# A change to a kernel

A Trainium2 kernel in raw Bass. Each change is traced through the code before it is run; then its result is given, and at the end why.

## The inputs

From the reference program:

~~~python
kernel_name = 'mk_decoder_preln_d1_seqx_r8_c8e0a4'
~~~

The reference program's inputs, by name, type and shape:

~~~text
x: float32 [32, 128, 128]
ctx_768: float32 [32, 128, 96]
L0_attn_Wh: float32 [128, 128]
L0_attn_bh: float32 [128]
L0_attn_Wq: float32 [128, 128]
L0_attn_bq: float32 [128]
L0_attn_Wk: float32 [128, 128]
L0_attn_bk: float32 [128]
L0_attn_Wv: float32 [128, 128]
L0_attn_bv: float32 [128]
L0_attn_beta: float32 [128]
L0_attn_ln_w: float32 [128]
L0_attn_ln_b: float32 [128]
L0_attn_Wo: float32 [128, 128]
L0_attn_bo: float32 [128]
L0_xattn_Wq: float32 [128, 1024]
L0_xattn_Wk: float32 [96, 1024]
L0_xattn_Wv: float32 [96, 1024]
L0_xattn_Wo: float32 [1024, 128]
L0_xattn_bo: float32 [128]
L0_ffn_gate_w: float32 [128, 8]
L0_ffn_sh_gate: float32 [128, 256]
L0_ffn_sh_up: float32 [128, 256]
L0_ffn_sh_down: float32 [256, 128]
L0_ffn_rt_gate: float32 [8, 128, 256]
L0_ffn_rt_up: float32 [8, 128, 256]
L0_ffn_rt_down: float32 [8, 256, 128]
~~~

## The kernel

This version passes the check below. Parts that the changes do not touch are left out, as marked.

~~~python
import itertools
from contextlib import ExitStack
import concourse.bass as bass
from concourse import mybir
F32 = mybir.dt.float32
F32R = mybir.dt.float32r
BF16 = mybir.dt.bfloat16
I32 = mybir.dt.int32
ALU = mybir.AluOpType
ACT = mybir.ActivationFunctionType
AX = mybir.AxisListType
P = 128
class Ring:
    def __init__(self, banks, ready, emptied):
        self.banks, self.ready, self.emptied = banks, ready, emptied
# ... lines 16 to 24 left out
    def made(self, name):
        return self.ready, self.index[name] + 1
# ... lines 27 to 37 left out
def decoder_layer(nc, x, ctx_in, Wh, bh, Wq, bq, Wk, bk, Wv, bv, beta, ln_w, ln_b, Wo, bo,
                  XWq, XWk, XWv, XWo, Xbo, gate_w, sh_gate, sh_up, sh_down, rt_gate, rt_up, rt_down,
                  r_scratch, routed, out):
    B, S, D = x.shape
    DE = ctx_in.shape[2]
    INNER = XWq.shape[1]
    DH = 64
    XH = INNER // DH
    AH = 16
    E, _, I = rt_gate.shape
    GB = 4
    NG = B // GB
    NC = 4
    NK = INNER // P
# ... lines 52 to 54 left out
    ROW = 2 * D + 1
# ... lines 56 to 62 left out
    with ctx:
# ... lines 64 to 76 left out
        b_hkv = sb("b_hkv", [P, 3 * D])
        beta_bc = sb("beta_bc", [P, D])
# ... lines 79 to 82 left out
        xwq_hi = sb("xwq_hi", [P, INNER], F32R)
        xwq_lo = sb("xwq_lo", [P, INNER], F32R)
        xwk_hi = sb("xwk_hi", [DE, INNER], F32R)
        xwk_lo = sb("xwk_lo", [DE, INNER], F32R)
        xwv_hi = sb("xwv_hi", [DE, INNER], F32R)
        xwv_lo = sb("xwv_lo", [DE, INNER], F32R)
# ... lines 89 to 106 left out
        x1 = sb("x1", [P, GB, D])
        stats = sb("stats", [P, 3, GB, 6])
        mv = sb("mv", [P, 3, GB, 2])
        var_eps = sb("var_eps", [P, 3, GB])
        rstd = sb("rstd", [P, 3, GB])
        qT = sb("qT", [P, 2, NK, 2 * S])
        kT = sb("kT", [P, 2, NK, 2 * S])
# ... lines 114 to 120 left out
        gate = sb("gate", [P, E])
# ... lines 122 to 124 left out
        before = sb("before", [P, P], BF16)
# ... lines 126 to 141 left out
        score = sb("score", [P, 2, GB])
        act3 = sb("act3", [P, I // P, GB * S])
        rank = sb("rank", [P, GB, E])
        row_f = sb("row_f", [P, GB])
        row_i = sb("row_i", [P, 2, GB], I32)
        record = sb("record", [P, 2, GB, ROW])
# ... lines 148 to 156 left out
        part = sb("part", [1, E, E])
        tiles_to = sb("tiles_to", [1, E])
        taken = sb("taken", [1, E + 1])
        first = sb("first", [1, E + 1])
# ... lines 161 to 168 left out
        x1n = xn
        x1n_first, gT_first = h3, h3T
        gT = qsT
        raw = x2[:].rearrange("p a b n -> p (a b n)")
        rawkvh, rawq1, rawgu = raw[:, 0:3 * D], raw[:, 3 * D:4 * D], raw[:, 4 * D:4 * D + 2 * I]
        rawq = prob[:, 0, 0:INNER]
        rawk = prob[0:DE, 0, INNER:2 * INNER]
        rawv = prob[0:DE, 1, 0:INNER]
# ... lines 177 to 191 left out
        wb_in = sem("bias_rows_landed")
        wl_in = sem("norm_and_output_rows_landed")
# ... lines 194 to 205 left out
        w_hi = sem("cross_weights_high_part")
        w_lo = sem("cross_weights_low_part")
# ... lines 208 to 214 left out
        x1_in = sem("x1_ready")
# ... lines 216 to 246 left out
        at_ready = sem("activation_turned")
        at_copied = sem("activation_turned_copied")
        dn_ready = sem("down_ready")
        y_done = sem("y_done")
        r1 = Ring(bank[2:6], sem("r1_made"), {"act": sem("r1_emptied_act"), "dve": sem("r1_emptied_dve")})
# ... lines 252 to 258 stand in the diff
        def unit_of_group(g):
            return g + 1 if g else 0
        def units_up_to(g):
            return g + 2
        def whole(u):
            return u >= 2
        PE_S1 = {(0, 2): "turn x", (0, 3): "project first pair", (1, 0): "project second pair",
                 (1, 1): "project q", (1, 2): "k^T v", (1, 3): "q k^T v", (2, 2): "turn gated",
                 (2, 0): "turn context", (2, 3): "output", (3, 2): "turn x1"}
        ACT_S1 = {(0, 2): "copy x^T", (1, 1): "sigmoids", (2, 2): "copy gated^T",
                  (2, 0): "context high", (3, 2): "x1^T high"}
        DVE_S1 = {(0, 0): "stats of x", (0, 1): "x normalised", (0, 2): "x^T low", (0, 3): "first pair", (1, 0): "second pair", (1, 2): "mask",
                  (1, 3): "attention", (2, 0): "gating, first half", (2, 1): "gating, second half",
# ... lines 272 to 288 stand in the diff
        PE_TAIL = {4: ["turn h"], 5: ["logits"], 6: ["gate and up 0"], 7: ["rank"], 8: ["gate and up 1"],
                   10: ["down"]}
        ACT_TAIL = {4: ["copy h^T"], 6: ["score", "tanh 0"], 8: ["tanh 1"]}
        DVE_TAIL = {3: ["normalise"], 4: ["h^T low"], 6: ["route", "activate 0"], 7: ["rows"], 8: ["activate 1"], 10: ["shared"]}
        POOL_TAIL = {2: ["rstd"], 7: ["record"], 10: ["scatter 0"], 11: ["scatter 1"], 12: ["scatter 2"],
                     13: ["scatter 3"]}
        TABLE_STEPS = (8, 9, 11)
        END_STEPS = range(9, 9 + E)
        S1_BANKS = {"turn x": [(0, "dve")], "project first pair": [(1, "dve"), (2, "dve")],
                    "project second pair": [(3, "dve"), (4, "dve")], "project q": [(5, "act")],
                    "k^T v": [(6, "dve"), (7, "dve")], "q k^T v": [(8, "dve"), (9, "dve")],
                    "turn gated": [(10, "act")], "output": [(11, "dve")], "turn context": [(13, "dve")],
                    "turn x1": [(12, "dve")]}
        def s1_banks(u, step):
            if whole(u):
                return S1_BANKS[step]
            if step == "project second pair" or (u, step) == (1, "turn context"):
                return []
            return S1_BANKS[step][:1] if step in ("k^T v", "q k^T v") else S1_BANKS[step]
        F_BANKS = {"turn h": [("h", "dve")], "logits": [("l", "dve")],
                   "gate and up 0": [("g0", "dve"), ("u0", "dve")], "rank": [("k", "dve")],
                   "gate and up 1": [("g1", "dve"), ("u1", "dve")], "down": [("d", "dve")]}
        def qk_of(n, b):
            if n == -4:
                return [("k", 0, b)]
            part = "k" if n % 2 else "q"
# ... lines 315 to 321 stand in the diff
            return 0 <= m < B
        for n in range(FIRST, LAST + 1):
            for b in range(NC):
                if live(n):
                    r1.add(("T", n, b), "act")
# ... lines 327 to 335 left out
                for unit, step in steps_at(PE_S1, S1_AT, n, b):
                    for u, engine in s1_banks(unit, step):
                        r2.add((("s1", unit), u), engine)
# ... lines 339 to 341 left out
        for step in itertools.chain.from_iterable(PE_TAIL.values()):
            for u, engine in F_BANKS[step]:
                r2.add((NG - 1, u), engine)
# ... lines 345 to 348 left out
        gu_bank = [r1.bank(("T", B - 1, NC - 1)), r1.bank(("PV", B - 1, 0))]
# ... lines 350 to 352 left out
        def _(sp):
            def load_x(g):
                sp.dma_start(xin[:, g % 2], x[GB * g:GB * g + GB].rearrange("b s d -> s b d"))\
                    .then_inc(x_in[g % 2], 16)
            def load_ctx(g):
                sp.dma_start(ctx_nat[:], ctx_in[GB * g:GB * g + GB].rearrange("b s d -> s b d"))\
                    .then_inc(c_in, 16)
            bc = lambda v: v.partition_broadcast(P)
            def load_first(half):
                two = slice(2 * half, 2 * half + 2)
# ... lines 363 to 375 stand in the diff
            sp.dma_start(rawv, XWv).then_inc(wx_in[2], 16)
            load_x(1)
            sp.dma_start(xwo[:], XWo.rearrange("(j p) n -> p j n", p=P)).then_inc(xwo_in, 16)
            sp.dma_start(gate[:], gate_w).then_inc(wm_in, 16)
            sp.dma_start(rawgu[:, 0:I], sh_gate).then_inc(wm_in, 16)
            sp.dma_start(rawgu[:, I:], sh_up).then_inc(wm_in, 16)
            sp.dma_start(sh_dn[:], sh_down.rearrange("(k p) n -> p k n", p=P)).then_inc(wm_in, 16)
            sp.wait_ge(consts, CONSTS)
            sp.dma_start(routed[E * REGION:E * REGION + P, :], blank[:]).then_inc(blank_in, 16)
            for g in range(1, NG):
                sp.wait_ge(*r2.made((("s1", unit_of_group(g - 1)), 13)))
                load_ctx(g)
                if g + 1 < NG:
                    sp.wait_ge(x1_in, units_up_to(g - 1))
                    load_x(g + 1)
            sp.wait_ge(s_ready, 4 * B)
            gu_v = rt_gu.rearrange("p (e c) -> p e c", e=E)
            sp.dma_start(gu_v[:, :, 0:I], rt_gate.rearrange("e h i -> h e i")).then_inc(wr_in, 16)
            sp.dma_start(gu_v[:, :, I:], rt_up.rearrange("e h i -> h e i")).then_inc(wr_in, 16)
            sp.dma_start(rt_dn.rearrange("p (k n) -> p k n", n=D),
                         rt_down.rearrange("e (k p) n -> p (e k) n", p=P)).then_inc(wr_in, 16)
            def load_tile(j):
                if j >= RING:
                    sp.wait_ge(out_in[j % RING], 16 * (j // RING))
                half, i = (0, j) if j < ROUND1 else (1, j - ROUND1)
                first_row = sp.value_load(row_tab[0:1, half, i:i + 1], min_val=0, max_val=E * REGION)
                sp.dma_start(rec[:, j % RING, :], routed[bass.ds(first_row, P), :]).then_inc(rec_in[j % RING], 16)
            sp.wait_ge(*r1.made(("T", B - 2, NC - 1)))
            sp.wait_ge(table, TABLE_1)
            sp.wait_ge(routed_in[0], 16 * GB * (NG // 2))
            sp.wait_ge(routed_in[1], 16 * GB * (NG // 2 - 1))
            for j in range(ROUND1):
                if j == EVEN:
                    sp.wait_ge(*r1.made(("T", B - 1, NC - 1)))
                load_tile(j)
            sp.wait_ge(blank_in, 16 * (E + 1))
            sp.wait_ge(routed_in[1], 16 * GB * (NG // 2))
            sp.wait_ge(table, TABLE_2)
# ... lines 414 to 416 left out
        def _(pool):
            def rstd_of(k, u):
                pool.wait_ge(stat_in[k], u + 1)
                of = slice(*UNITS[u][1:])
                nc.gpsimd.tensor_tensor(rstd[:, k, of], var_eps[:, k, of], neg_half[:, of], ALU.pow)\
                    .then_inc(rstd_in[k], 1)
            def normalise(dst, src, k, c, u):
                pool.wait_ge(rstd_in[k], u + 1)
                nc.gpsimd.tensor_tensor(dst, src, spread(mv[:, k, :, 0], 2, D), ALU.subtract).then_inc(centred[c], 1)
                pool.wait_ge(centred[c], u - 1)
                nc.gpsimd.tensor_tensor(dst, dst, spread(rstd[:, k], 2, D), ALU.mult).then_inc(normed[k], 1)
            def s1(u, step):
                g, b0, b1 = UNITS[u]
                of = slice(b0, b1)
                if step == "rstd of x":
                    rstd_of(0, u)
# ... lines 433 to 439 stand in the diff
                    nc.gpsimd.tensor_tensor(hb[:, of], hkv[:, of, 0:D], spread(lnb_bc[:], 1, b1 - b0), ALU.mult)\
                        .then_inc(gate_in, 1)
                if step == "rstd of attention":
                    rstd_of(1, u)
                if step == "rstd of x1":
                    rstd_of(2, u)
                if step == "residual":
                    pool.wait_ge(x1_in, u + 1)
                    nc.gpsimd.tensor_tensor(x1b[:, g % 2, of], x1[:, of], spread(xbo_bc[:], 1, b1 - b0), ALU.add)\
                        .then_inc(x1b_in, 1)
            def ffn(g, step):
                if step == "rstd":
                    pool.wait_ge(x2_in, g + 1)
                    nc.gpsimd.tensor_tensor(rstd3[:], var3[:], neg_half[:], ALU.pow).then_inc(rstd3_in, 1)
                if step == "record":
# ... lines 455 to 457 left out
                    nc.gpsimd.tensor_tensor(record[:, g % 2, :, 0:D], h3[:], spread(score[:, 1], 2, D), ALU.mult)\
                        .then_inc(rec_h, 1)
                    nc.gpsimd.iota(record[:, g % 2, :, 2 * D].bitcast(I32), [[S, GB]], base=GB * S * g,
                                   channel_multiplier=1).then_inc(rec_t, 1)
                if step.startswith("scatter"):
# ... lines 463 to 466 left out
                    for b in range(GB) if step == "scatter" else (int(step[-1]),):
                        pool.indirect_dma_start(
                            routed, bass.IndirectOffsetOnAxis(ap=row_i[:, g % 2, b:b + 1], axis=0),
                            record[:, g % 2, b, :], None).then_inc(routed_in[g % 2], 16)
            def norm_probs(m, c):
                pool.wait_ge(rec_done, 2 * m + c // 2 + 1)
                cols = slice(c * NC * S, (c + 1) * NC * S)
                view = prob[:, m % 2, cols].rearrange("p (h k) -> p h k", k=S)
                nc.gpsimd.tensor_tensor(view, view, spread(rden[:, m % 2, c * NC:(c + 1) * NC], 2, S), ALU.mult)\
# ... lines 476 to 484 left out
            for d in range(D // AH):
                pool.wait_ge(consts, CONSTS_FIRST + 2 + d)
                nc.gpsimd.affine_select(out=hm, in_=hm, compare_op=ALU.not_equal, fill=1.0, base=-AH * d,
                                        pattern=[[0, KVW // AH], [-1, AH]], channel_multiplier=1)\
                    .then_inc(consts, 1)
# ... lines 490 to 509 stand in the diff
            nc.gpsimd.iota(tile_off[:], [[P, ROUND1]], base=0, **ramp).then_inc(consts, 1)
            nc.gpsimd.memset(taken[:], 0.0).then_inc(consts, 1)
            nc.gpsimd.memset(upto[:], 1.0).then_inc(consts, 1)
# ... lines 513 to 519 stand in the diff
                        norm_probs(n, 2)
                        norm_probs(n, 3)
                    if b == 2 and live(n + 1):
# ... lines 523 to 529 stand in the diff
            def write_out(j):
                pool.wait_ge(y_done, j + 1)
                pool.indirect_dma_start(
                    out.rearrange("b s d -> (b s) d"),
                    bass.IndirectOffsetOnAxis(ap=rec[:, j % RING, 2 * D:].bitcast(I32), axis=0),
                    yo[:, j % RING, :], None, bounds_check=TOKENS - 1, oob_is_err=False)\
                    .then_inc(out_in[j % RING], 16)
            for j in range(TILES + 3):
                if 0 <= j - 3 < TILES:
                    write_out(j - 3)
                for step in POOL_TAIL.get(j, ()):
                    ffn(NG - 1, step)
# ... lines 542 to 544 left out
        def _(dve):
# ... lines 546 to 550 left out
            def stats_of(k, src, b0, b1):
                for b in range(b0, b1):
                    last = nc.vector.bn_stats(stats[:, k, b, :], src[:, b, :])
                link(last)
                for b in range(b0, b1):
                    last = nc.vector.bn_aggr(mv[:, k, b, :], stats[:, k, b, :])
                link(last)
                nc.vector.tensor_scalar(var_eps[:, k, b0:b1], mv[:, k, b0:b1, 1], EPS, None, ALU.add)\
                    .then_inc(stat_in[k], 1)
            def normalise_first(dst, src, k, u):
                dve.wait_ge(rstd_in[k], u + 1)
                for b in range(*UNITS[u][1:]):
                    last = nc.vector.tensor_scalar(dst[:, b, :], src[:, b, :], mv[:, k, b, 0:1], rstd[:, k, b:b + 1],
                                                   ALU.subtract, ALU.mult)
                last.then_inc(normed[k], 1)
            def made(ring, name):
                dve.wait_ge(*ring.made(name))
                return ring.bank(name)
            def s1(u, step):
                g, b0, b1 = UNITS[u]
                of, cols = slice(b0, b1), slice(b0 * S, b1 * S)
# ... lines 572 to 580 left out
                if step == "x^T low":
                    ps = made(r2, (name, 0))
                    dve.wait_ge(xT_hi, u + 1)
                    nc.vector.tensor_tensor(xnT_lo[:, cols], ps[:, cols], xnT_hi[:, cols].bitcast(F32), ALU.subtract)\
                        .then_inc(r2.emptied["dve"], 1)
                if step == "first pair" or (step == "second pair" and whole(u)):
                    for i in ((1, 2) if step == "first pair" else (3, 4)):
# ... lines 588 to 590 left out
                        nc.vector.tensor_tensor(hkv[:, b0 + i - 1, 0:3 * D], ps[:, 0:3 * D], b_hkv[:], ALU.add)\
                            .then_inc(r2.emptied["dve"], 1)
                if step == "mask":
                    for i in range((b1 - b0) // 2):
# ... lines 595 to 598 left out
                        last.then_inc(r2.emptied["dve"], 1)
                if step == "attention":
                    for i in range((b1 - b0) // 2):
# ... lines 602 to 610 left out
                        last.then_inc(r2.emptied["dve"], 1)
                    dve.wait_ge(*r2.freed((name, 9 if whole(u) else 8)))
# ... lines 613 to 628 left out
                if step == "x1":
# ... lines 630 to 635 left out
                    nc.vector.tensor_tensor(x1[:, of], t[:, of], spread(bo_bc[:], 1, b1 - b0), ALU.add)\
                        .then_inc(r2.emptied["dve"], 1)
# ... lines 638 to 644 left out
                if step == "context low" and u != 1:
                    ps = made(r2, (name, 13))
                    dve.wait_ge(hi_in[0], g + 1)
                    nc.vector.tensor_tensor(ctxT_lo[:, g % 2], ps[0:DE, :], ctxT_hi[:, g % 2].bitcast(F32),
                                            ALU.subtract).then_inc(r2.emptied["dve"], 1)
                if step == "x1^T low":
                    ps = made(r2, (name, 12))
                    dve.wait_ge(hi_in[1], u + 1)
                    nc.vector.tensor_tensor(xn2T_lo[:, g % 2, cols], ps[:, cols], xn2T_hi[:, g % 2, cols].bitcast(F32),
                                            ALU.subtract).then_inc(r2.emptied["dve"], 1)
            def ffn(g, step):
# ... lines 656 to 661 left out
                if step == "h^T low":
                    ps = made(r2, (g, "h"))
                    dve.wait_ge(h3_hi, g + 1)
                    nc.vector.tensor_tensor(h3T_lo[:], ps[:], h3T_hi[:].bitcast(F32), ALU.subtract)\
                        .then_inc(r2.emptied["dve"], 1)
                if step == "route":
# ... lines 668 to 671 left out
                    nc.vector.tensor_tensor(found[:], lg, spread(top[:], 2, E), ALU.is_equal)\
                        .then_inc(r2.emptied["dve"], 1)
# ... lines 674 to 678 left out
                if step in ("activate 0", "activate 1"):
# ... lines 680 to 682 left out
                    nc.vector.scalar_tensor_tensor(out=act3[:, k, :], in0=act3[:, k, :], scalar=1.0, in1=gps[:],
                                                   op0=ALU.add, op1=ALU.mult).then_inc(r2.emptied["dve"], 1)
                    ups = made(r2, (g, f"u{k}"))
                    dve.wait_ge(*r2.freed((g, f"g{k}")))
                    nc.vector.scalar_tensor_tensor(out=act3[:, k, :], in0=act3[:, k, :], scalar=0.5, in1=ups[:],
                                                   op0=ALU.mult, op1=ALU.mult).then_inc(r2.emptied["dve"], 1)
                if step == "rows":
                    dve.wait_ge(score_t, g + 1)
                    nc.vector.tensor_scalar(score[:, 1, :], score[:, 0, :], 0.5, 0.5, ALU.mult, ALU.add)\
                        .then_inc(score_in, 1)
                    ps = made(r2, (g, "k"))
                    link(nc.vector.tensor_tensor(rank[:], ps[:, 0:GB * E].rearrange("p (b e) -> p b e", e=E),
                                                 spread(next_row[:], 1, GB), ALU.add))
                    nc.vector.tensor_tensor(next_row[:], ps[:, GB * E:GB * E + E], next_row[:], ALU.add)\
                        .then_inc(r2.emptied["dve"], 1)
                    link(nc.vector.tensor_tensor(rank[:], rank[:], onehot[:], ALU.mult))
                    link(nc.vector.tensor_reduce(row_f[:], rank[:], AX.X, ALU.add))
# ... lines 700 to 702 left out
                if step == "shared":
                    ps = made(r2, (g, "d"))
                    if g >= 2:
                        dve.wait_ge(routed_in[g % 2], 16 * GB * (g // 2))
                    nc.vector.tensor_tensor(record[:, g % 2, :, D:2 * D], ps[:].rearrange("p (b n) -> p b n", n=D),
                                            x2[:, g % 2], ALU.add).then_inc(r2.emptied["dve"], 1)
                    dve.wait_ge(*r2.freed((g, "d")))
                    dve.sem_inc(rec_x, 1)
            def row_max(m, c):
                dve.wait_ge(s_ready, NC * m + c + 1)
                nc.vector.tensor_reduce(mneg[:, m % 2, c * NC:(c + 1) * NC],
                                        bank[c % 2][:].rearrange("p (h k) -> p h k", k=S), AX.X, ALU.max,
                                        negate=True).then_inc(max_done, 1)
            def reciprocal(m, j):
                dve.wait_ge(exp_done, NC * m + 2 * j + 2)
# ... lines 718 to 727 stand in the diff
                    .then_inc(r1.emptied["dve"], 1)
            def residual(m):
                g, b = m // GB, m % GB
                ps = made(r1, ("out", m))
                dve.wait_ge(x1b_in, unit_of_pair(m // 2) + 1)
                nc.vector.tensor_tensor(x2[:, g % 2, b, :], ps[:, 0:D], x1b[:, g % 2, b, :], ALU.add)\
                    .then_inc(r1.emptied["dve"], 1)
# ... lines 735 to 744 left out
            def count_tiles(tiles, compare):
                entry(nc.vector.tensor_tensor(over[:], spread(cnt[:], 2, TOKENS // P), steps[:], compare))
                entry(nc.vector.tensor_reduce(ntiles[:], over[:], AX.X, ALU.add))
                entry(nc.vector.tensor_tensor(part[:], spread(ntiles[:], 1, E), upto[:], ALU.mult))
                entry(nc.vector.tensor_reduce(tiles_to[:], part[:], AX.X, ALU.add))
                nc.vector.scalar_tensor_tensor(out=ntiles[:], in0=ntiles[:], scalar=-float(P), in1=stride[:],
                                               op0=ALU.mult, op1=ALU.add)
                entry(nc.vector.tensor_tensor(passed[:, 0:tiles, :], spread(tiles_to[:], 1, tiles),
                                              tile_no[:, 0:tiles, :], ALU.is_le))
            def fill_table(half, tiles):
                entry(nc.vector.tensor_reduce(t_expert[:, 0:tiles], passed[:, 0:tiles, :], AX.X, ALU.add))
                nc.vector.tensor_scalar(exp_tab[:, half, 0:tiles], t_expert[:, 0:tiles], float(E - 1), None, ALU.min)
                entry(nc.vector.tensor_tensor(skipped[:, 0:tiles, :], passed[:, 0:tiles, :],
                                              spread(ntiles[:], 1, tiles), ALU.mult))
                entry(nc.vector.tensor_reduce(t_row[:, 0:tiles], skipped[:, 0:tiles, :], AX.X, ALU.add))
                entry(nc.vector.scalar_tensor_tensor(out=t_row[:, 0:tiles], in0=t_row[:, 0:tiles],
                                                     scalar=first[:, 0:1], in1=tile_off[:, 0:tiles], op0=ALU.add,
# ... lines 762 to 764 left out
            def first_table():
                nc.vector.tensor_copy(first[:, 0:E], region[:])
                nc.vector.memset(first[:, E:], float(E * REGION))
                nc.vector.memset(stride[:], float(REGION))
                entry(nc.vector.scalar_tensor_tensor(out=cnt[:], in0=next_row[0:1, :], scalar=-float(P),
                                                     in1=region[:], op0=ALU.add, op1=ALU.subtract))
# ... lines 771 to 773 left out
                entry(nc.vector.tensor_tensor(cnt[:], taken[:, 1:], taken[:, 0:E], ALU.subtract))
                entry(nc.vector.scalar_tensor_tensor(out=first[:, 0:E], in0=cnt[:], scalar=float(P), in1=region[:],
                                                     op0=ALU.mult, op1=ALU.add))
                entry(nc.vector.tensor_tensor(stride[:], first[:, 1:], first[:, 0:E], ALU.subtract))
                assert entries[0] == TABLE_1
            def second_table(third):
                if third == 0:
                    entry(nc.vector.tensor_copy(tail_i[:], next_row[0:1, :]))
                    assert entries[0] == TAILS
                    entry(nc.vector.tensor_tensor(cnt[:], next_row[0:1, :], first[:, 0:E], ALU.subtract))
# ... lines 784 to 788 left out
            for n in range(FIRST, B):
                for b in range(NC):
# ... lines 791 to 796 left out
                        row_max(n + 1, b + 1)
                    if b % 2 and live(n + 1):
                        empty_v(n + 1, b // 2)
                    for piece in qk_of(n, b):
                        if qk_engine(*piece) == "dve":
# ... lines 802 to 824 stand in the diff
                        s1(u, step)
                        if u == 0 and step == "x normalised":
                            dve.wait_ge(w1_hi, 1)
                            nc.vector.tensor_tensor(wkvh_lo[:], rawkvh, wkvh_hi[:].bitcast(F32), ALU.subtract)
                            nc.vector.tensor_tensor(wq_lo[:], rawq1, wq_hi[:].bitcast(F32), ALU.subtract)\
                                .then_inc(w1_lo, 1)
                    for g, step in steps_at(DVE_F, F_AT, n, b):
                        if g == 0 and step == "route":
                            dve.wait_ge(consts, CONSTS)
                        ffn(g, step)
                    if (n, b) == (B - 2, 3):
                        dve.wait_ge(*r2.freed((NG - 2, "k")))
                        first_table()
            def activate(j):
# ... lines 839 to 842 left out
                nc.vector.scalar_tensor_tensor(out=act4[:, j % 2], in0=tanh4[:, j % 2], scalar=1.0, in1=ps[:, 0:I],
                                               op0=ALU.add, op1=ALU.mult).then_inc(act_half, 1)
                dve.wait_ge(act_half, j + 1)
                nc.vector.scalar_tensor_tensor(out=act4[:, j % 2], in0=act4[:, j % 2], scalar=0.5,
                                               in1=ps[:, I:2 * I], op0=ALU.mult, op1=ALU.mult)\
# ... lines 848 to 854 left out
            for j in range(TILES + 3):
                if 0 <= j - 1 < TILES:
                    activate(j - 1)
                if 0 <= j - 3 < TILES:
                    finish(j - 3)
                if j == 2:
                    residual(B - 1)
                for step in DVE_TAIL.get(j, ()):
                    ffn(NG - 1, step)
                if j in TABLE_STEPS:
                    if j == TABLE_STEPS[0]:
                        dve.wait_ge(*r2.freed((NG - 1, "k")))
                    second_table(TABLE_STEPS.index(j))
        @block.scalar
        def _(act):
            def made(ring, name):
                act.wait_ge(*ring.made(name))
                return ring.bank(name)
            def s1(u, step):
                g, b0, b1 = UNITS[u]
                of, cols = slice(b0, b1), slice(b0 * S, b1 * S)
                name = ("s1", u)
                if step == "copy x^T":
                    nc.scalar.copy(xnT_hi[:, cols], made(r2, (name, 0))[:, cols]).then_inc(xT_hi, 1)
                if step == "sigmoids":
                    ps = made(r2, (name, 5))
                    if u == 0:
                        act.wait_ge(bq_in, 16)
                    nc.scalar.activation(qsT[:, cols], ps[:, cols], ACT.Sigmoid, bias=bq_col[:])\
                        .then_inc(r2.emptied["act"], 1)
# ... lines 885 to 891 stand in the diff
                    nc.scalar.copy(xn2T_hi[:, g % 2, cols], made(r2, (name, 12))[:, cols]).then_inc(hi_in[1], 1)
            def ffn(g, step):
                if step == "copy h^T":
                    nc.scalar.copy(h3T_hi[:], made(r2, (g, "h"))[:])
                    nc.scalar.copy(h3T[:], r2.bank((g, "h"))[:]).then_inc(h3_hi, 1)
                if step == "score":
                    act.wait_ge(top_in, g + 1)
                    nc.scalar.activation(score[:, 0, :], top[:], ACT.Tanh, scale=0.5).then_inc(score_t, 1)
                if step in ("tanh 0", "tanh 1"):
                    k = int(step[-1])
                    ps = made(r2, (g, f"g{k}"))
                    nc.scalar.activation(act3[:, k, :], ps[:], ACT.Tanh, scale=0.5).then_inc(tanh_in, 1)
            def exp_chunk(m, c):
                act.wait_ge(max_done, NC * m + c + 1)
                for i in range(NC):
                    p = c * NC + i
# ... lines 908 to 910 left out
                last.then_inc(exp_done, 1)
            def empty_T(m, c):
                nc.scalar.copy(probT[:, m % 2, c * 512:(c + 1) * 512], made(r1, ("T", m, c))[:])\
                    .then_inc(r1.emptied["act"], 1)
            def empty_PV(m, j):
# ... lines 916 to 925 stand in the diff
                tail = act.value_load(tail_i[0:1, e:e + 1], min_val=e * REGION, max_val=e * REGION + TOKENS)
                act.dma_start(routed[bass.ds(tail, P), :], blank[:]).then_inc(blank_in, 16)
            bc = lambda v: v.partition_broadcast(P)
# ... lines 929 to 938 stand in the diff
            for n in range(FIRST, B):
                for b in range(NC):
                    if (n, b) == (-1, 2):
                        act.wait_ge(wm_in, 16 * 4)
                        nc.scalar.copy(sh_gu_hi[:], rawgu).then_inc(wm_hi, 1)
# ... lines 944 to 952 left out
                        empty_PV(n - 1, 1)
                    for u, step in steps_at(ACT_S1, S1_AT, n, b):
                        s1(u, step)
                    if (n, b) == (FIRST, 3):
                        act.wait_ge(wx_in[0], 16)
# ... lines 958 to 964 stand in the diff
                    for g, step in steps_at(ACT_F, F_AT, n, b):
                        ffn(g, step)
            for j in range(TILES + 3):
                if j < TILES:
                    act.wait_ge(ft_ready, j + 1)
                    nc.scalar.copy(recT[:, j % 2], bank[0][:, 0:P]).then_inc(ft_copied, 1)
# ... lines 971 to 976 left out
                if 0 <= j - 2 < TILES:
# ... lines 978 to 980 left out
                    nc.scalar.copy(act4T[:, j % 2], at_bank[j % 2][:, 0:I]).then_inc(at_copied, 1)
                if j < 2:
                    empty_PV(B - 1, j)
                for step in ACT_TAIL.get(j, ()):
                    ffn(NG - 1, step)
# ... lines 986 to 988 left out
        def _(pe):
# ... lines 990 to 998 left out
            def turned(name, src, b0=0, b1=GB, wide=D):
                ps = claim(r2, name)
                for b in range(b0, b1):
                    last = pe.transpose(ps[0:wide, b * S:(b + 1) * S], src[:, b, 0:wide], ident[:])
                last.then_inc(r2.ready, 1)
            def s1(u, step):
                g, b0, b1 = UNITS[u]
                cols = slice(b0 * S, b1 * S)
                name = ("s1", u)
                if step == "turn x":
                    pe.wait_ge(normed[0], u + 1)
                    turned((name, 0), xn, b0, b1)
                if step == "project first pair" or (step == "project second pair" and whole(u)):
                    pe.wait_ge(*r2.freed((name, 0)))
                    for i in ((1, 2) if step == "project first pair" else (3, 4)):
                        ps = claim(r2, (name, i))
                        b = b0 + i - 1
                        product3(ps[:, 0:3 * D], xnT_hi[:, b * S:(b + 1) * S], xnT_lo[:, b * S:(b + 1) * S], wkvh_hi[:],
                                 wkvh_lo[:]).then_inc(r2.ready, 1)
                if step == "project q":
                    product3(claim(r2, (name, 5))[:, cols], wq_hi[:], wq_lo[:], xnT_hi[:, cols], xnT_lo[:, cols])\
                        .then_inc(r2.ready, 1)
                if step == "k^T v":
                    pe.wait_ge(k_sig, u + 1)
                    for i in range((b1 - b0) // 2):
                        ps = claim(r2, (name, 6 + i))
                        for j in range(2):
                            b = b0 + 2 * i + j
# ... lines 1027 to 1029 left out
                if step == "q k^T v":
                    for i in range((b1 - b0) // 2):
                        ps = claim(r2, (name, 8 + i))
                        pe.wait_ge(*r2.freed((name, 6 + i)))
                        for j in range(2):
                            b = b0 + 2 * i + j
                            last = pe.matmul(ps[:, j * KVW:(j + 1) * KVW], qsT[:, b * S:(b + 1) * S], kvm[:, b, :],
                                             start=True, stop=True)
                        last.then_inc(r2.ready, 1)
                if step == "turn gated":
                    pe.wait_ge(normed[1], u + 1)
                    turned((name, 10), attn, b0, b1)
                if step == "output":
                    ps = claim(r2, (name, 11))
# ... lines 1044 to 1050 stand in the diff
                    last.then_inc(r2.ready, 1)
                if step == "turn context" and u != 1:
                    pe.wait_ge(c_in, 16 * (g + 1))
# ... lines 1054 to 1060 stand in the diff
                    turned((g, "h"), h3)
                if step == "logits":
                    ps = claim(r2, (g, "l"))
                    pe.wait_ge(*r2.freed((g, "h")))
                    if g == 0:
                        pe.wait_ge(wm_lo, 1)
                    for b in range(GB):
                        last = pe.matmul(ps[:, b * E:(b + 1) * E], h3T[:, b * S:(b + 1) * S], gate[:],
                                         start=True, stop=True)
                    last.then_inc(r2.ready, 1)
                if step in ("gate and up 0", "gate and up 1"):
# ... lines 1072 to 1075 left out
                if step == "rank":
# ... lines 1077 to 1088 left out
                if step == "down":
# ... lines 1090 to 1096 left out
            def scores(m, j):
                pair, cols = m // 2, slice((m % 2) * S, (m % 2) * S + S)
                if j == 0 and m % 2 == 0:
                    pe.wait_ge(*r1.freed(("q", pair, 2)))
                    pe.wait_ge(*r1.freed(("q", pair, 3)))
                    if m == 0:
                        pe.wait_ge(*r1.freed(("k", pair, 3)))
                if 2 * m + j > 0:
                    pe.wait_ge(exp_done, NC * m + 2 * j)
                for i in range(4):
                    for half in range(2):
                        rows = slice(DH * half, DH * half + DH)
# ... lines 1109 to 1112 left out
            def turn_probs(m, c):
                ps = claim(r1, ("T", m, c))
                pe.wait_ge(norm_done, NC * m + c + 1)
# ... lines 1116 to 1119 left out
            def prob_v(m, j):
                ps = claim(r1, ("PV", m, j))
                pe.wait_ge(*r1.freed(("v", m, j)))
                pe.wait_ge(*r1.freed(("T", m, 2 * j + 1)))
# ... lines 1124 to 1139 left out
            def make_qk(part, pair, i):
                ps = claim(r1, (part, pair, i))
                g = pair // 2
                cols = slice((pair % 2) * 2 * S, (pair % 2) * 2 * S + 2 * S)
                if i == 0:
                    unit, use = (unit_of_pair(pair), 12) if part == "q" else (unit_of_group(g), 13)
                    pe.wait_ge(*r2.freed((("s1", unit), use)))
                    if pair == 0:
                        pe.wait_ge(w_lo, 1 if part == "k" else 2)
                for c in range(2):
                    w = slice((2 * i + c) * P, (2 * i + c + 1) * P)
                    dst = ps[:, c * 2 * S:(c + 1) * 2 * S]
# ... lines 1152 to 1158 left out
            def make_v(m, half):
                ps = claim(r1, ("v", m, half))
                g, b = m // GB, m % GB
                keys, cols = slice(b * S, (b + 1) * S), slice(half * 512, (half + 1) * 512)
                if m == 0:
                    pe.wait_ge(w_lo, 3)
# ... lines 1165 to 1190 left out
            def expert_of(j):
                half, i = (0, j) if j < ROUND1 else (1, j - ROUND1)
# ... lines 1193 to 1263 left out
~~~

## The check

Each version is built for the chip and then run in the instruction-level simulator with its race detector on. The run must end, and the outputs must be finite and agree with the reference within bounds. A version can fail by a data race, a semaphore race, a deadlock, NaN or inf, wrong values, a read of memory that it has not written, or a refusal by the build. The simulator fills memory that was never written with NaN and refuses most reads of bytes that still belong to an earlier tile. The race detector takes semaphore waits and drains, with what follows from them, as order. Queue order serves between TensorE's matmuls and transposes, except in the row-tile case below; on another engine it does not order a compute instruction's write after an earlier compute instruction's read, whatever the distance. It also counts as data races, when nothing orders them, two engines on one PSUM bank and 32-partition quadrant, reads included; two matmuls from different row tiles of one tiling mode into one bank and quadrant; and two Pool instructions in which different Q7 cores both read or both write the same 16 partitions, the cores being counted from each operand's start partition. A wait on an engine's compute instruction covers its earlier compute instructions. Most reads of SBUF or PSUM bytes last written under another tensor's name are refused, padding included.

## Change 1, to the kernel above

~~~diff
--- before.py
+++ after.py
@@ -252,7 +252,8 @@
         r2 = Ring(bank[6:8], sem("r2_made"), {"act": sem("r2_emptied_act"), "dve": sem("r2_emptied_dve")})
         FIRST, LAST = -6, B
         UNITS = [(0, 0, 2), (0, 2, GB)] + [(g, 0, GB) for g in range(1, NG)]
-        S1_AT = [NC * FIRST, NC * FIRST + 11] + [NC * (GB * g - 6) for g in range(1, NG)]
+        FRONT = NC * FIRST
+        S1_AT = [FRONT, FRONT, -NC] + [NC * (GB * g - 6) for g in range(2, NG)]
         F_AT = [NC * (GB * g + GB) for g in range(NG - 1)]
         def unit_of_pair(pair):
             return pair if pair < 2 else pair // 2 + 1
@@ -272,17 +273,26 @@
                   (2, 1.5): "context low", (2, 3): "x1", (3, 0): "x1 normalised", (3, 2): "x1^T low"}
         POOL_S1 = {(0, 0): "rstd of x", (0, 1): "normalise x", (1, 1): "gate terms",
                    (1, 3): "rstd of attention", (2, 3): "rstd of x1", (3, 0): "normalise x1",
-                   (3, 1): "residual"}
+                   (3, 3): "residual"}
         PE_F = {(1, 3): "turn h", (2, 0): "logits", (2, 1): "gate and up 0", (2, 2): "rank",
-                (4, 1): "gate and up 1", (5, 0): "down"}
-        ACT_F = {(1, 3): "copy h^T", (2, 0): "score", (2, 1): "tanh 0", (4, 1): "tanh 1"}
+                (5, 0): "gate and up 1", (5, 1): "down"}
+        ACT_F = {(1, 3): "copy h^T", (2, 0): "score", (2, 1): "tanh 0", (5, 0): "tanh 1"}
         DVE_F = {(1, 1): "normalise", (1, 3): "h^T low", (2, 0): "route", (2, 1): "activate 0", (2, 2): "rows",
-                 (4, 1): "activate 1", (5, 0): "shared"}
-        POOL_F = {(0, 3): "rstd", (2, 3): "record", (5, 1): "scatter"}
+                 (5, 0): "activate 1", (5, 1): "shared"}
+        POOL_F = {(0, 3): "rstd", (2, 3): "record", (5, 2): "scatter"}
         L6 = F_AT[-1]
-        MOVED = {(NG - 2, "gate and up 1"): L6 + 10, (NG - 2, "tanh 1"): L6 + 10, (NG - 2, "activate 1"): L6 + 10,
-                 (NG - 2, "down"): L6 + 11, (NG - 2, "shared"): L6 + 11, (NG - 2, "scatter"): L6 + 11,
-                 (0, "turn context"): S1_AT[0] + 4, (0, "context high"): S1_AT[0] + 4, (0, "context low"): S1_AT[0] + 5}
+        LATE = {NG - 2: {4: ("normalise",), 5: ("turn h", "copy h^T", "h^T low"), 6: ("logits", "score", "route"),
+                         7: ("gate and up 0", "tanh 0", "activate 0", "rank", "rows"),
+                         8: ("gate and up 1", "tanh 1", "activate 1", "record"), 9: ("down", "shared", "scatter")}}
+        HALF = {0: ("stats of x",), 4: ("x normalised", "turn x", "copy x^T", "x^T low", "project first pair", "first pair"),
+                5: ("project q", "sigmoids"), 8: ("k^T v", "mask"), 9: ("q k^T v",), 10: ("attention",),
+                11: ("gating, first half",), 12: ("gating, second half",),
+                13: ("turn gated", "copy gated^T", "output"), 14: ("x1",), 16: ("x1 normalised",),
+                20: ("turn x1", "x1^T high", "x1^T low")}
+        MOVED = {(NG - 2, step): L6 + beat for beat, steps_ in LATE[NG - 2].items() for step in steps_}
+        MOVED.update({(1, step): FRONT + beat for beat, steps_ in HALF.items() for step in steps_})
+        MOVED.update({(0, "turn context"): FRONT + 4, (0, "context high"): FRONT + 4, (0, "context low"): FRONT + 4,
+                      (2, "turn context"): 0, (2, "context high"): 0, (2, "context low"): 1})
         def steps_at(table_, starts, n, b):
             return [(u, step) for u, a in enumerate(starts) for (slot, beat), step in table_.items()
                     if MOVED.get((u, step), a + NC * slot + int(beat)) == NC * n + b]
@@ -315,7 +325,7 @@
             pair = (n + 3) // 2 if n % 2 else (n + 2) // 2
             if not (part == "k") <= pair < B // 2:
                 return []
-            return [(part, pair, i) for i in (((), (), (0, 1), (2, 3))[b] if n == 0 else (b,))]
+            return [(part, pair, i) for i in (range(4 * (b // 3)) if n == 2 else (b,))]
         def qk_engine(part, pair, i):
             return "act" if i % 2 or (part, pair) == ("k", 0) else "dve"
         def live(m):
@@ -363,13 +373,15 @@
                 sp.dma_start(xin[:, 0, two], x[two].rearrange("b s d -> s b d")).then_inc(x0_in[half], 16)
             load_first(0)
             sp.dma_start(rawq1, Wq).then_inc(w_in, 16)
+            sp.dma_start(b_hkv[:, 0:D], bc(bh)).then_inc(wb_in, 16)
+            sp.dma_start(beta_bc[:], bc(beta)).then_inc(wb_in, 16)
             sp.dma_start(bq_col[:], bq.rearrange("(p o) -> p o", o=1)).then_inc(bq_in, 16)
+            load_first(1)
             sp.dma_start(rawk, XWk).then_inc(wx_in[0], 16)
             load_ctx(0)
             sp.dma_start(lnw_bc[:], bc(ln_w)).then_inc(wl_in, 16)
             sp.dma_start(lnb_bc[:], bc(ln_b)).then_inc(wl_in, 16)
             sp.dma_start(wo[:], Wo).then_inc(wo_in, 16)
-            load_first(1)
             sp.dma_start(rawq, XWq).then_inc(wx_in[1], 16)
             sp.dma_start(bo_bc[:], bc(bo)).then_inc(wl_in, 16)
             sp.dma_start(xbo_bc[:], bc(Xbo)).then_inc(wl_in, 16)
@@ -433,7 +445,7 @@
                 if step == "normalise x" and whole(u):
                     normalise(xn[:], xin[:, g % 2], 0, 0, u)
                 if step == "normalise x1" and whole(u):
-                    normalise(x1n[:], x1[:], 2, 1, u)
+                    normalise(x1n_first[:] if u == 2 else x1n[:], x1[:], 2, 1, u)
                 if step == "gate terms":
                     pool.wait_ge(*r2.freed((("s1", u), 4 if whole(u) else 2)))
                     nc.gpsimd.tensor_tensor(hw[:, of], hkv[:, of, 0:D], spread(lnw_bc[:], 1, b1 - b0), ALU.mult)
@@ -490,20 +502,33 @@
             s1(0, "rstd of x")
             pool.wait_ge(wb_in, 16 * 4)
             nc.gpsimd.tensor_tensor(b_hkv[:, 0:D], b_hkv[:, 0:D], beta_bc[:], ALU.add).then_inc(consts, 1)
+            s1(1, "rstd of x")
+            pool.wait_ge(w_hi, 1)
+            nc.gpsimd.tensor_tensor(xwk_lo[:], rawk, xwk_hi[:].bitcast(F32), ALU.subtract).then_inc(w_lo, 1)
             pool.wait_ge(wl_in, 16 * 4)
             s1(0, "gate terms")
+            s1(1, "gate terms")
+            pool.wait_ge(w_hi, 2)
+            nc.gpsimd.tensor_tensor(xwq_lo[:], rawq, xwq_hi[:].bitcast(F32), ALU.subtract).then_inc(w_lo, 1)
             nc.gpsimd.memset(before[:], 1.0).then_inc(consts, 1)
             pool.wait_ge(consts, CONSTS_S1 + 1)
             nc.gpsimd.affine_select(out=before[:], in_=before[:], compare_op=ALU.is_gt, fill=0.0, base=0,
                                     pattern=[[1, P]], channel_multiplier=-1).then_inc(consts, 1)
             nc.gpsimd.memset(ones16[:], 1.0).then_inc(consts, 1)
             ramp = dict(channel_multiplier=0, allow_small_or_imprecise_dtypes=True)
+            s1(0, "rstd of attention")
+            s1(1, "rstd of attention")
             nc.gpsimd.iota(expert_m[:], [[0, GB], [1, E]], base=-E, **ramp).then_inc(consts, 1)
             nc.gpsimd.iota(next_row[:], [[REGION, E]], base=0, **ramp).then_inc(consts, 1)
             nc.gpsimd.memset(blank[:, 0:2 * D], 0.0).then_inc(consts, 1)
             nc.gpsimd.iota(blank[:, 2 * D:].bitcast(I32), [[0, 1]], base=TOKENS, channel_multiplier=1)\
                 .then_inc(consts, 1)
-            s1(0, "rstd of attention")
+            s1(0, "rstd of x1")
+            s1(0, "residual")
+            pool.wait_ge(w_hi, 3)
+            nc.gpsimd.tensor_tensor(xwv_lo[:], rawv, xwv_hi[:].bitcast(F32), ALU.subtract).then_inc(w_lo, 1)
+            s1(1, "rstd of x1")
+            s1(1, "residual")
             nc.gpsimd.iota(region[:], [[REGION, E]], base=0, **ramp).then_inc(consts, 1)
             nc.gpsimd.iota(steps[:], [[0, E], [P, TOKENS // P]], base=0, **ramp).then_inc(consts, 1)
             nc.gpsimd.iota(tile_no[:], [[1, ROUND1], [0, E]], base=0, **ramp).then_inc(consts, 1)
@@ -513,7 +538,6 @@
             pool.wait_ge(consts, CONSTS - 1)
             nc.gpsimd.affine_select(out=upto[:], in_=upto[:], compare_op=ALU.is_ge, fill=0.0, base=0,
                                     pattern=[[1, E], [-1, E]], channel_multiplier=0).then_inc(consts, 1)
-            EARLY = ("rstd of x", "gate terms", "rstd of attention")
             for n in range(FIRST, B):
                 for b in range(NC):
                     if b == 0 and live(n):
@@ -523,7 +547,7 @@
                         norm_probs(n + 1, 0)
                         norm_probs(n + 1, 1)
                     for u, step in steps_at(POOL_S1, S1_AT, n, b):
-                        if u > 0 or step not in EARLY:
+                        if whole(u):
                             s1(u, step)
                     for g, step in steps_at(POOL_F, F_AT, n, b):
                         ffn(g, step)
@@ -718,10 +742,13 @@
                 cols = slice(8 * j, 8 * j + 8)
                 nc.vector.reciprocal(rden[:, m % 2, cols], den[:, m % 2, cols]).then_inc(rec_done, 1)
             def empty_qk(part, pair, i):
-                ps = made(r1, (part, pair, i))
-                dst = qT if part == "q" else kT
-                nc.vector.tensor_copy(dst[:, pair % 2, 2 * i:2 * i + 2, :],
-                                      ps[:].rearrange("p (k n) -> p k n", k=2)).then_inc(r1.emptied["dve"], 1)
+                src = made(r1, (part, pair, i))[:].rearrange("p (k n) -> p k n", k=2)
+                of = slice(2 * i, 2 * i + 2)
+                if part == "q":
+                    last = nc.vector.tensor_scalar(qT[:, pair % 2, of, :], src, DH ** -0.5, None, ALU.mult)
+                else:
+                    last = nc.vector.tensor_copy(kT[:, pair % 2, of, :], src)
+                last.then_inc(r1.emptied["dve"], 1)
             def empty_v(m, half):
                 ps = made(r1, ("v", m, half))
                 nc.vector.tensor_copy(V[:, m % 2, half * 512:(half + 1) * 512], ps[:])\
@@ -802,23 +829,10 @@
                             empty_qk(*piece)
                     if b == 2 and live(n - 1):
                         residual(n - 1)
-                    if (n, b) == (FIRST + 1, 1):
-                        dve.wait_ge(w_hi, 1)
-                        nc.vector.tensor_tensor(xwk_lo[:], rawk, xwk_hi[:].bitcast(F32), ALU.subtract)\
-                            .then_inc(w_lo, 1)
-                    if (n, b) == (FIRST + 2, 2):
-                        dve.wait_ge(w_hi, 2)
-                        nc.vector.scalar_tensor_tensor(out=xwq_lo[:], in0=rawq, scalar=DH ** -0.5,
-                                                       in1=xwq_hi[:].bitcast(F32), op0=ALU.mult,
-                                                       op1=ALU.subtract).then_inc(w_lo, 1)
                     if (n, b) == (-1, 3):
                         dve.wait_ge(wm_hi, 1)
                         nc.vector.tensor_tensor(sh_gu_lo[:], rawgu, sh_gu_hi[:].bitcast(F32), ALU.subtract)\
                             .then_inc(wm_lo, 1)
-                    if (n, b) == (FIRST + 4, 1):
-                        dve.wait_ge(w_hi, 3)
-                        nc.vector.tensor_tensor(xwv_lo[:], rawv, xwv_hi[:].bitcast(F32), ALU.subtract)\
-                            .then_inc(w_lo, 1)
                     for u, step in steps_at(DVE_S1, S1_AT, n, b):
                         if u == 0 and step == "first pair":
                             dve.wait_ge(consts, CONSTS_S1)
@@ -885,7 +899,7 @@
                     act.wait_ge(*r2.freed((name, 4 if whole(u) else 2)))
                     nc.scalar.activation(hkv[:, of, D:2 * D], hkv[:, of, D:2 * D], ACT.Sigmoid).then_inc(k_sig, 1)
                 if step == "copy gated^T":
-                    nc.scalar.copy((gT if whole(u) else gT_first)[:, cols], made(r2, (name, 10))[:, cols]).then_inc(r2.emptied["act"], 1)
+                    nc.scalar.copy((gT_first if u <= 2 else gT)[:, cols], made(r2, (name, 10))[:, cols]).then_inc(r2.emptied["act"], 1)
                 if step == "context high" and u != 1:
                     nc.scalar.copy(ctxT_hi[:, g % 2], made(r2, (name, 13))[0:DE, :]).then_inc(hi_in[0], 1)
                 if step == "x1^T high":
@@ -916,10 +930,13 @@
                 nc.scalar.copy(oT[:, m % 2, j * 512:(j + 1) * 512], made(r1, ("PV", m, j))[:])\
                     .then_inc(r1.emptied["act"], 1)
             def empty_qk(part, pair, i):
-                ps = made(r1, (part, pair, i))
-                dst = qT if part == "q" else kT
-                nc.scalar.copy(dst[:, pair % 2, 2 * i:2 * i + 2, :],
-                               ps[:].rearrange("p (k n) -> p k n", k=2)).then_inc(r1.emptied["act"], 1)
+                src = made(r1, (part, pair, i))[:].rearrange("p (k n) -> p k n", k=2)
+                of = slice(2 * i, 2 * i + 2)
+                if part == "q":
+                    last = nc.scalar.mul(qT[:, pair % 2, of, :], src, DH ** -0.5)
+                else:
+                    last = nc.scalar.copy(kT[:, pair % 2, of, :], src)
+                last.then_inc(r1.emptied["act"], 1)
             def end_region(e):
                 if e == 0:
                     act.wait_ge(table, TAILS)
@@ -929,10 +946,8 @@
             act.dma_start(rawkvh[:, 0:D], Wh).then_inc(w_in, 16)
             act.dma_start(rawkvh[:, D:2 * D], Wk).then_inc(w_in, 16)
             act.dma_start(rawkvh[:, 2 * D:], Wv).then_inc(w_in, 16)
-            act.dma_start(b_hkv[:, 0:D], bc(bh)).then_inc(wb_in, 16)
             act.dma_start(b_hkv[:, D:2 * D], bc(bk)).then_inc(wb_in, 16)
             act.dma_start(b_hkv[:, 2 * D:], bc(bv)).then_inc(wb_in, 16)
-            act.dma_start(beta_bc[:], bc(beta)).then_inc(wb_in, 16)
             act.wait_ge(w_in, 16 * 4)
             nc.scalar.copy(wkvh_hi[:], rawkvh)
             nc.scalar.copy(wq_hi[:], rawq1).then_inc(w1_hi, 1)
@@ -958,7 +973,7 @@
                         nc.scalar.copy(xwk_hi[:], rawk).then_inc(w_hi, 1)
                     if (n, b) == (FIRST + 1, 2):
                         act.wait_ge(wx_in[1], 16)
-                        nc.scalar.mul(xwq_hi[:], rawq, DH ** -0.5).then_inc(w_hi, 1)
+                        nc.scalar.copy(xwq_hi[:], rawq).then_inc(w_hi, 1)
                     if (n, b) == (FIRST + 2, 3):
                         act.wait_ge(wx_in[2], 16)
                         nc.scalar.copy(xwv_hi[:], rawv).then_inc(w_hi, 1)
@@ -1044,7 +1059,7 @@
                     pe.wait_ge(*r2.freed((name, 10)))
                     if u == 0:
                         pe.wait_ge(wo_in, 16)
-                    t = gT if whole(u) else gT_first
+                    t = gT_first if u <= 2 else gT
                     for b in range(b0, b1):
                         last = pe.matmul(ps[:, b * D:(b + 1) * D], t[:, b * S:(b + 1) * S], wo[:],
                                          start=True, stop=True)
@@ -1054,7 +1069,7 @@
                     turned((name, 13), ctx_nat, wide=DE)
                 if step == "turn x1":
                     pe.wait_ge(normed[2], u + 1)
-                    turned((name, 12), x1n if whole(u) else x1n_first, b0, b1)
+                    turned((name, 12), x1n_first if u <= 2 else x1n, b0, b1)
             def ffn(g, step):
                 if step == "turn h":
                     pe.wait_ge(h3_in, g + 1)
~~~

### Trace

1. Hunks in order.
 - `S1_AT`: units 0 and 1 both start at FRONT = -24, unit 2 at -4, later ones unchanged.
 - `POOL_S1`, the F tables, `LATE`, `HALF`, `MOVED`: beats of residual, the ffn tail, unit 1 and the context steps.
 - `qk_of`: n = 0 spread over four beats, n = 2 gathered at b = 3 (ring r1, qT).
 - SP and ACT loads: `b_hkv`, `beta_bc`, `load_first(1)` moved (wb_in, x0_in).
 - Pool: `normalise` target h3 for unit 2; preamble gains units 0 and 1, and xwk_lo, xwq_lo, xwv_lo (w_lo, w_hi).
 - DVE: those three subtractions removed; `empty_qk` scales q.
 - ACT: `empty_qk` scales q, xwq_hi unscaled, gated^T target for u <= 2.
 - PE: output and turn x1 read h3T and h3 for u <= 2.

2. wb_in. SP now issues two loads and ACT two, so `pool.wait_ge(wb_in, 16 * 4)` still needs all four. Closed. The `bq_in` count is untouched.

3. w_lo. Pool writes k, then q, then v, each with `.then_inc(w_lo, 1)`; PE waits 1, 2 and 3 in that meaning. All three are SBUF operands, legal on Pool. The raw buffers lie in `prob`: rawk and rawq in half 0, rawv in half 1. PE's k, q and v products wait on w_lo, and the scores that feed `exp_chunk` come after the k and q products. Closed for k and q; v passes through `make_v(0)`, whose place in the PE loop is left out.

4. The scale. xwq_hi and xwq_lo are now both unscaled, and q is multiplied by `DH ** -0.5` on either emptying engine. The product is the same up to rounding.

5. Pool preamble against deadlock. `s1(1, "rstd of x")` needs stat_in[0] = 2, given by DVE at beat FRONT+0. w_hi 1 comes from ACT at beat 3, w_hi 2 at beat 6, w_hi 3 at beat 11. Gate terms of unit 1 need bank 2 of unit 1 freed, DVE beat 4. `rstd of attention` of units 0 and 1 follow beats 7 and 10. `rstd of x1` of unit 0 needs DVE beat 11. DVE at beat 12 needs that and Pool's `rstd of attention` of unit 1. No cycle shows.

6. Could h3 as `x1n_first` for unit 2 clash? Pool writes it at beat -4+12 = 8 after `rstd_of(2, 2)` waited stat_in[2] >= 3 from DVE at beat 7. DVE had by then passed `x1^T low` of unit 1 (beat -4), which waited for PE's turn. The later h3 write by `ffn(0)` at beat 21 follows DVE's wait on unit 2's use 12. Closed.

7. qk at n = 2, b = 3 is beat 11; unit 2's turn x1 is at -4+14 = 10. Four pieces fit the four r1 banks, and pieces alternate DVE, ACT, DVE, ACT. q of pair 1 at beats 0 to 3 follows unit 1's x1^T at FRONT+20 = -4. Closed.

8. Ring r2 is counted per engine: `emptied["dve"]` is one semaphore, and `freed(name)` can only name a count in the order of `r2.add`. So DVE must empty in that order. The order from PE_S1, relative to FRONT:
 - 2: (0,0); 3: (0,1), (0,2); 4: (0,13), (1,0), (1,1), (1,2)
 - 5: (0,5), (1,5) for act; 6: (0,6); 7: (0,8); 8: (1,6); 9: (1,8)
 - 10: (0,10) act; 11: (0,11); 13: (1,10) act, (1,11)
 - 14: (0,12); 20: (1,12).
 
 The dve entries numbered: (0,0)=1, (0,1)=2, (0,2)=3, (0,13)=4, (1,0)=5, (1,1)=6, (1,2)=7, (0,6)=8, (0,8)=9, (1,6)=10, (1,8)=11, (0,11)=12, (1,11)=13, (0,12)=14, (1,12)=15.

9. DVE's order: beats 2 to 4 give 1 to 7 (at beat 4, unit 0's "context low" precedes unit 1's steps). Beat 6: 8. Beat 7: 9. Beat 8: 10. Beat 10: 11. Beat 11: 12. At beat 14 two steps meet. Unit 0's `(3, 2): "x1^T low"` is not moved: FRONT + 12 + 2 = 14. Unit 1's `14: ("x1",)` is also at FRONT + 14. `steps_at` runs `for u, a in enumerate(starts)` outermost, so unit 0 goes first. DVE therefore empties (0,12) before (1,11), the reverse of the ring.

10. Does the reversal hang? `x1^T low` of unit 0 waits for PE's (0,12), which needs normed[2] = 1 (DVE beat 12) and the bank two entries back, (1,10), emptied by ACT at beat 13. It does not need (1,11) freed. DVE goes on. No hang.

11. Does PE overwrite (1,11) too early? (1,12) takes its bank when the dve count reaches 13, which (0,12)'s increment already gives. But `pe.wait_ge(normed[2], u + 1)` for unit 1 needs DVE's normalise at beat 16, after x1 of unit 1. Closed. `make_qk` for q pair 0 waits for count 14, met by x1 of unit 1, which covers (0,12). Closed.

12. What of waits on (1,11) by DVE itself? The write `nc.vector.tensor_tensor(x1[:, of], t[:, of], ...)` carries only `.then_inc(r2.emptied["dve"], 1)`. Yet x1 is read at once by `stats_of(2, ...)`, whose bn_stats has no wait of its own, and x1_in must be raised once x1 exists. The lines after the write are left out. With no other increment on the write, the semaphore that likely shows x1 landed is the dve count, in the form shown in "attention" (`dve.wait_ge(*r2.freed((name, 9 if whole(u) else 8)))`) and in "shared" (`dve.wait_ge(*r2.freed((g, "d")))` and then `dve.sem_inc(rec_x, 1)`).

13. For unit 1 that wait is for count 13. Before x1 of unit 1 is issued, 12 increments from entries 1 to 12 stand, and `x1^T low` of unit 0 supplies number 13. The write of x1[:, 2:4] supplies number 14. So the wait passes without the write having landed, and the statistics read x1 unordered. The Trainium skill's VectorE page says the pipeline drain does not make a same-engine read-after-write safe without a semaphore. An early x1_in would likewise let Pool's `residual` read x1 of unit 1 too soon.

14. Did the old schedule have this? Unit 1 started 11 beats after unit 0: its output came at beat 22 and unit 0's turn x1 at beat 14, both engines in that order. The reversal is new.

15. Other places. Unit 2's use 12 and unit 3's use 0 meet at beat 10, unit 2 first on both engines. x1b slots: unit g is written at 16g-9, read from 16g+6; the old reader of the slot ends at 16g-14, before DVE's x1 at 16g-13 that Pool waits on. Closed.

16. Weighing. The one fault found is the reversed emptying at beat FRONT+14, which makes unit 1's self-wait on x1 void on every schedule. Its weak point is that the wait itself is unprinted, though the write has no other increment. The forecast is a data race on x1 in the VectorE queue.

Verdict before the run: it fails with a data race (chance of passing: 15 in 100).

### Result

The version failed with a data race.

~~~text
RaceCondition: Single-core race (core 0)
READ(x1) without proper synchronization with prior op WRITE(x1) which is DVE instruction #62, but this READ is only synchronized with DVE instructions through #61.
Prior Instruction I-1632 : DVE TensorTensor wait:S[norm_and_output_rows_landed]>=64 out=[dt.float32@x1_set+256:[[512, 128], [1, 256]]] in=[dt.float32@bank6_set+256:[[512, 128], [1, 256]], dt.float32@bo_bc_set:[[128, 128], [0, 2], [1, 128]]] op=AluOpType.add  update:S[r2_emptied_dve]++1
Current Instruction I-1634 : DVE TensorScalarPtr wait:S[r2_emptied_dve]>=13 out=[dt.float32@x1_set+256:[[512, 128], [1, 256]]] in=[dt.float32@x1_set+256:[[512, 128], [1, 256]], 0, dt.float32@xin_set+256:[[1024, 128], [1, 256]]] op0=AluOpType.max reverse0=False op1=AluOpType.add reverse1=False apply_transpose=False is_tensor_scalar_addr=False is_scalar_tensor_tensor=True is_tensor_tensor_scan=False negate_second_output=False  update:S[x1_ready]++1
~~~

## Trying a fix

Steps 9, 12 and 13 found it. I-1632 is unit 1's add into `x1[:, of]`; I-1634, the reader that raises `x1_ready`, waits for `r2_emptied_dve` >= 13, a count already supplied by unit 0's `x1^T low`. The cure is ring order on VectorE, obtained by moving unit 1's `x1` one beat earlier.

~~~diff
--- before.py
+++ after.py
@@ -288,5 +288,5 @@
                 5: ("project q", "sigmoids"), 8: ("k^T v", "mask"), 9: ("q k^T v",), 10: ("attention",),
                 11: ("gating, first half",), 12: ("gating, second half",),
-                13: ("turn gated", "copy gated^T", "output"), 14: ("x1",), 16: ("x1 normalised",),
+                13: ("turn gated", "copy gated^T", "output", "x1"), 16: ("x1 normalised",),
                 20: ("turn x1", "x1^T high", "x1^T low")}
         MOVED = {(NG - 2, step): L6 + beat for beat, steps_ in LATE[NG - 2].items() for step in steps_}
~~~

At FRONT+13 `x1` of unit 1 gives count 13, and unit 0's `x1^T low` at FRONT+14 gives 14, so the wait for 13 covers the add. PE's output and ACT's copy stand at beat 13 and need only VectorE's gating at beat 12, so no cycle appears. Ring order and every count stay. The other printed beats keep ring order. What remains is a second fault in left-out lines, such as a shared scratch buffer. Chance of passing: 80 in 100.

The patched version passed the check.

The run confirms the order: unit 1's `x1` before unit 0's `x1^T low`, with the same ring, in the simulator and not on a chip. The patch cures the fault and gives up the beat between unit 1's "output" and "x1", which now meet in one beat. The forecast's "need only VectorE's gating at beat 12" is false: "output" also waits for ACT's emptying, `r2.freed((name, 10))`.

## Why change 1 failed

The deciding rule is that a wait on a shared count must reach the producer's own increment, so, where that wait is the only order, no later entry of `r2` that the same engine empties may be emptied ahead of the one that the wait names. It comes from the message and from the code's counting. Before the change, unit 1 started 11 beats after unit 0, which kept both orders the same for units 0 and 1. On a chip the wait is equally void, and the Trainium skill's VectorE page says its pipeline drain does not make a same-engine read-after-write safe; the harm itself is not run.

The trace in hindsight. The forecast of a data race on x1 was right; steps 8, 9, 12 and 13 decided it. Step 13 is partly false: "the statistics read x1 unordered". The reported reader is the in-place update of x1 (max, then add of `xin`) that carries `S[x1_ready]++1`, so the "early x1_in" there is not what the message shows. The same mistake stands in step 12: "x1 is read at once by `stats_of(2, ...)`". The numbers 13 and 14 hold. Step 15's beats 16g-9 and 16g-13 do not hold for group 1, whose unit now starts at beat -4: its residual stands at beat 11 and its `x1` at beat 7, still before the reading from beat 22, and no earlier group held that slot. Steps 12, 13 and 16 rested on left-out lines for the wait; the message settles it as `>=13`. Step 3's place of `make_v` is left out; the patched version runs with the same preamble, in the simulator only.

To carry over. When a schedule change interleaves two units that share one counting semaphore per engine, check that the engine empties banks in the order in which they are claimed, ties within a beat included, since a wait on a position can otherwise be met by another unit's increment. That is a fault only where nothing else gives the order: step 11 shows a wait that the same reversal leaves harmless.
